# A change to a kernel

A Trainium2 kernel in raw Bass. Each change is traced through the code before it is run; then its result is given, and at the end why.

## The inputs

The reference program's inputs, by name, type and shape:

~~~text
L0_attn_x: float32 [2, 2048, 256]
L0_attn_qkv_w: float32 [768, 256]
L0_attn_qkv_b: float32 [768]
L0_attn_out_w: float32 [256, 256]
L0_attn_out_b: float32 [256]
L0_ffn_router_w0: float32 [256, 32]
L0_ffn_wg0: float32 [32, 256, 128]
L0_ffn_wu0: float32 [32, 256, 128]
L0_ffn_wd0: float32 [32, 128, 256]
L0_ffn_router_w1: float32 [256, 32]
L0_ffn_wg1: float32 [32, 256, 128]
L0_ffn_wu1: float32 [32, 256, 128]
L0_ffn_wd1: float32 [32, 128, 256]
L1_attn_Wq: float32 [256, 256]
L1_attn_Wk: float32 [256, 256]
L1_attn_Wv: float32 [256, 256]
L1_attn_Wb: float32 [256, 16]
L1_attn_Wg: float32 [256, 16]
L1_attn_Wo: float32 [256, 256]
L1_attn_bo: float32 [256]
L1_attn_ln1_g: float32 [256]
L1_attn_ln1_b: float32 [256]
L1_attn_ln2_g: float32 [256]
L1_attn_ln2_b: float32 [256]
L1_attn_w1: float32 [256, 1024]
L1_attn_b1: float32 [1024]
L1_attn_w2: float32 [1024, 256]
L1_attn_b2: float32 [256]
L1_ffn_norm_g: float32 [256]
L1_ffn_norm_b: float32 [256]
L1_ffn_slot_g: float32 [256]
L1_ffn_slot_b: float32 [256]
L1_ffn_scale: float32 [1]
L1_ffn_slot_embeds: float32 [16, 64, 256]
L1_ffn_Wg: float32 [16, 256, 512]
L1_ffn_bg: float32 [16, 512]
L1_ffn_Wu: float32 [16, 256, 512]
L1_ffn_bu: float32 [16, 512]
L1_ffn_Wd: float32 [16, 512, 256]
L1_ffn_bd: float32 [16, 256]
~~~

## The kernel

This version passes the check below. Parts that the changes do not touch are left out, as marked.

~~~python
from contextlib import ExitStack
import numpy as np
import concourse.bass as bass
from concourse import mybir
F32 = mybir.dt.float32
BF16 = mybir.dt.bfloat16
I32 = mybir.dt.int32
U32 = mybir.dt.uint32
ALU = mybir.AluOpType
ACT = mybir.ActivationFunctionType
X = mybir.AxisListType.X
P = 128
D = 256
# ... lines 14 to 18 left out
ST = S // P
H = 16
HD = D // H
EPS = 1e-5
class Steps:
    def __init__(self, sem, per=1, ahead=2):
        self.sem, self.per, self.ahead = sem, per, ahead
    def prime(self, eng):
        eng.sem_inc(self.sem, self.per * self.ahead)
    def at(self, t, j=None):
        return t * self.per + (self.ahead * self.per + (self.per if j is None else j))
    def before(self, t, back=None):
        back = self.ahead if back is None else back
        return t * self.per + (self.ahead - back + 1) * self.per
class Transfers:
    def __init__(self, sems, per=1, soft=False):
        self.sems, self.per, self.primed, self.ring = sems, per, 0 if soft else 32, len(sems)
    def prime(self, eng):
        for s in self.sems:
            eng.sem_inc(s, 32 * self.per)
    def at(self, t, p):
        step = 32 // self.ring
        return t * (step * self.per) + (self.primed + 32 - step * p) * self.per
# ... lines 42 to 45 left out
    def before(self, t, p):
        return t * (16 * self.per) + (32 - 16 * p) * self.per
def hold(eng, gate):
    eng.sem_inc(gate, 1)
# ... lines 50 to 64 left out
class Semaphores:
# ... lines 66 to 71 left out
    def take(self, name, soft=False):
        if soft:
            return self.lasting.enter_context(self.nc.semaphore(name))
# ... lines 75 to 79 left out
            def _(sp):
                for sem in self.taken:
                    sp.sem_clear(sem)
        self.ctx.close()
        self.taken = []
class Phase:
    def __init__(self, nc, name, sems):
        self.nc, self.name, self.sems, self.ctx = nc, name, sems, ExitStack()
# ... lines 88 to 92 left out
    def sb(self, name, shape, dt=F32):
        return self.ctx.enter_context(self.nc.sbuf_tensor(f"{self.name}_{name}", shape, dt))
    def ps(self, name, shape, dt=F32):
        return self.ctx.enter_context(self.nc.psum_tensor(f"{self.name}_{name}", shape, dt))
    def sem(self, name, soft=False):
        return self.sems.take(f"{self.name}_{name}", soft)
    def steps(self, name, per=1, ahead=2):
        return Steps(self.sem(name), per, ahead)
# ... lines 101 to 106 left out
def identity(nc, ph, ident):
    zeroed, made = ph.sem("ident_zeroed"), ph.sem("ident_made")
    with nc.Block() as block:
        @block.gpsimd
        def _(pool):
            pool.memset(ident[:, :], 0.0).then_inc(zeroed, 1)
            pool.wait_ge(zeroed, 1)
            pool.affine_select(out=ident[:, :], in_=ident[:, :], compare_op=ALU.not_equal, fill=1.0,
                               base=0, pattern=[[-1, P]], channel_multiplier=1).then_inc(made, 1)
            pool.wait_ge(made, 1)
GT = 4
GP = GT * P
# ... lines 119 to 142 left out
def phase_qkv(nc, sems, x, qkv_w, qkv_b, rope, qk_sb, v_sb, ident):
# ... lines 144 to 148 left out
    with Phase(nc, "qkv", sems) as ph:
# ... lines 150 to 165 left out
        gate = ph.sem("gate")
        w_in_landed = ph.sem("w_in_landed")
        consts_in = ph.sem("consts_in")
        set_up = ph.sem("set_up")
# ... lines 170 to 174 left out
        turned = ph.steps("turned", KD)
# ... lines 176 to 180 left out
        block = ph.block()
# ... lines 182 to 195 left out
        def _(v):
# ... lines 197 to 199 left out
            def normalise(t, p):
                v.wait_ge(x_landed.sems[p], x_landed.at(t, p))
                v.wait_ge(turned.sem, turned.before(t))
                hold(v, gate)
                layer_norm(v, t, norm, roots, x_in[:, p], xn[:, p], stats, mv, veps[:, :], rstd, gate)
            def rotate(t, p):
# ... lines 206 to 221 left out
                v.tensor_tensor(out[:, :, :, 0:HE], prod[:, 0, :, :, :], prod[:, 1, :, :, :],
                                ALU.subtract).then_inc(first_half.sem, 1)
            staged(v, N, normalise, rotate)
        @block.gpsimd
        def _(pool):
            roots.prime(pool)
            second_half.prime(pool)
            pool.memset(neg_half[:, :], -0.5).then_inc(set_up, 1)
            pool.wait_ge(set_up, 1)
# ... lines 231 to 247 left out
        def _(pe):
# ... lines 249 to 258 left out
            def turn_and_project(t, p):
                pe.wait_ge(norm.sem, norm.at(t))
                pe.wait_ge(xn_t_ready.sem, xn_t_ready.before(t, 1))
                for k in range(KD):
                    for i in range(GT):
                        mm = pe.transpose(ps_t[k][:, i * P:(i + 1) * P], xn[:, p, i, k * P:(k + 1) * P], ident[:, :])
                    mm.then_inc(turned.sem, 1)
# ... lines 266 to 275 left out
        def _(act):
            w_kept.prime(act)
            xn_t_ready.prime(act)
            for c in range(WC):
                act.wait_ge(w_turned.sem, w_turned.at(c))
                nc.scalar.copy(w_t[:, :, c * P:(c + 1) * P],
                               ps_t[c % 2][:, 0:D].rearrange("q (k n) -> q k n", k=KD)).then_inc(w_kept.sem, 1)
            def keep(t, p):
                act.wait_ge(projected.sem, projected.before(t, 1))
                for k in range(KD):
# ... lines 286 to 292 stand in the diff
    W = 512
    CH = S // W
    NH = 2
    GK = 4
    VW = 32
    STEPS = S // W * (ST // GK)
# ... lines 299 to 311 stand in the diff
        rest = ph.sb("rest", [P, 2, ST, HD])
        k_t = ph.sb("k_t", [P, 2, S], BF16)
        q_t = ph.sb("q_t", [P, 2, S], BF16)
        prob = ph.sb("prob", [P, RING, 2, W])
        v_h = ph.sb("v_h", [P, 2, ST, VW])
        o_t = ph.sb("o_t", [P, W])
# ... lines 318 to 343 stand in the diff
        o_kept = ph.steps("o_kept", CH)
        o_turned = ph.steps("o_turned", CH)
        o_summed = ph.steps("o_summed", CH)
# ... lines 347 to 402 stand in the diff
                pool.wait_ge(o_summed.sem, o_summed.at(n, chunk + 1))
# ... lines 404 to 613 stand in the diff
            out = o_sb[:, :, :].rearrange("q n (h d) -> q (n h) d", h=H)
            v.tensor_tensor(out, out, sums[:, :, :].rearrange("q n h -> q (n h)").unsqueeze(2).to_broadcast([P, NT * H, HD]),
                            ALU.mult).then_inc(divided, 1)
E = 32
G = 2
GE = G * E
TOPK = 2
HID = 128
SLOT_TILES = T * TOPK // P + E
SLOTS = SLOT_TILES * P
def phase_route(nc, sems, x, o_sb, out_w, out_b, routers, x1_sb, xn_sb, lg_sb, top_val, top_idx, ident):
    N = NT // GT
    with Phase(nc, "route", sems) as ph:
# ... lines 627 to 646 left out
        gate = ph.sem("gate")
# ... lines 648 to 655 left out
        o_turned = ph.steps("o_turned", KD)
# ... lines 657 to 665 left out
        block = ph.block()
# ... lines 667 to 693 left out
        def _(pe):
# ... lines 695 to 702 left out
            def project(t, p):
                pe.wait_ge(copied.sem, copied.at(t))
                pe.wait_ge(o_t_ready.sem, o_t_ready.before(t, 1))
                for k in range(KD):
                    for i in range(GT):
                        mm = pe.transpose(ps_o[k][:, i * P:(i + 1) * P], o_c[:, p, i, k * P:(k + 1) * P], ident[:, :])
                    mm.then_inc(o_turned.sem, 1)
# ... lines 710 to 730 left out
        def _(act):
# ... lines 732 to 737 left out
            def fetch(t, p):
                act.wait_ge(o_turned.sem, o_turned.before(t))
                hold(act, gate)
                nc.scalar.copy(flat(o_c[:, p, :, :]), flat(o_sb[:, bass.ds(t * GT, GT), :])).then_inc(copied.sem, 1)
            def keep_o(t, p):
                act.wait_ge(projected.sem, projected.before(t, 1))
                for k in range(KD):
                    act.wait_ge(o_turned.sem, o_turned.at(t, k + 1))
                    nc.scalar.copy(turn_t[:, 0, k, :], ps_o[k][:, :]).then_inc(o_t_ready.sem, 1)
# ... lines 747 to 787 left out
def phase_slots(nc, sems, lg_sb, top_val, top_idx, weight, pos, tile_expert):
    TE = SLOT_TILES + 1
    with Phase(nc, "slots", sems) as ph:
# ... lines 791 to 795 left out
        before = ph.sb("before", [P, NT + 1, GE], BF16)
# ... lines 797 to 813 left out
        step = ph.sem("step")
# ... lines 815 to 817 left out
        block = ph.block()
# ... lines 819 to 909 left out
        def _(act):
            act.wait_ge(step, n["shifted"])
            nc.scalar.activation(work[:, :, :, :], work[:, :, :, :], ACT.Exp).then_inc(exped, 1)
            nc.scalar.activation(gap[:, :, :, :], gap[:, :, :, :], ACT.Exp).then_inc(exped, 1)
# ... lines 914 to 943 left out
def zero_slots(nc, sp, zeros, slots_x, slots_y, zeroed):
    rows = slots_x.shape[0]
    view = slots_x.rearrange("(n p r) c -> n p (r c)", p=P, r=2)
    for n in range(rows // (2 * P)):
        sp.dma_start(view[n], zeros[:, 0:2 * D]).then_inc(zeroed, 16)
    for g in range(G):
        end = (g + 1) * (SLOTS + P)
        sp.dma_start(slots_y[end - P:end, :], zeros[:, 0:D]).then_inc(zeroed, 16)
ZEROINGS = G * (SLOTS + P) // (2 * P) + G
# ... lines 953 to 971 left out
        gate = ph.sem("gate")
        down_landed = ph.sem("down_landed")
        x_landed = ph.transfers("x_landed")
        turned = ph.steps("turned", ahead=2 * GT)
# ... lines 976 to 984 left out
        block = ph.block()
# ... lines 986 to 1010 left out
        def _(pool):
            if g == 0:
                for to in range(G):
                    scatter_tokens(pool, to, xn_sb, pos, slots_x, scattered[to])
                pool.wait_ge(scattered[G - 1], 16 * SCATTERS)
# ... lines 1016 to 1108 left out
        gate = ph.sem("gate")
        consts_in = ph.sem("consts_in")
        set_up = ph.sem("set_up")
# ... lines 1112 to 1121 left out
        kept = ph.steps("kept", 2)
        turned = ph.steps("turned", KD)
# ... lines 1124 to 1131 left out
        block = ph.block()
# ... lines 1133 to 1320 left out
        gate = ph.sem("gate")
# ... lines 1322 to 1334 left out
        block = ph.block()
# ... lines 1336 to 1525 left out
        gate = ph.sem("gate")
# ... lines 1527 to 1535 left out
        block = ph.block()
# ... lines 1537 to 1651 left out
            def keep(t, p):
                act.wait_ge(summed.sem, summed.at(t))
                act.wait_ge(stored.sems[p], stored.before(t, p))
                for b in range(B):
                    nc.scalar.copy(o_out[:, p, b, :].rearrange("q (h w v) -> q h w v", h=H, w=VQ),
                                   ps[p][:, :].rearrange("q (v w b h) -> q b h w v", v=V4, w=VQ, b=B)[:, b]).then_inc(o_ready.sem, 1)
# ... lines 1658 to 1671 left out
        o_t = ph.sb("o_t", [P, 2, KD, GP])
# ... lines 1673 to 1689 left out
        gate = ph.sem("gate")
        consts_in = ph.sem("consts_in")
        set_up = ph.sem("set_up")
# ... lines 1693 to 1696 left out
        o_turned = ph.steps("o_turned", KD)
        o_kept = ph.steps("o_kept", KD)
# ... lines 1699 to 1715 left out
        block = ph.block()
# ... lines 1717 to 1897 left out
        gate = ph.sem("gate")
        consts_in = ph.sem("consts_in")
        set_up = ph.sem("set_up")
        fetched = ph.steps("fetched")
        turned = ph.steps("turned")
        kept = ph.steps("kept", KD)
# ... lines 1904 to 1908 left out
        block = ph.block()
# ... lines 1910 to 1920 left out
        def _(act):
            fetched.prime(act)
            def fetch(t, p):
                act.wait_ge(turned.sem, turned.before(t))
                hold(act, gate)
                nc.scalar.copy(flat(xs[:, p]), flat(xf_sb[:, bass.ds(t * GT, GT), :])).then_inc(fetched.sem, 1)
            staged(act, N, fetch)
# ... lines 1928 to 1936 left out
            def turn(t, p):
                pe.wait_ge(fetched.sem, fetched.at(t))
                turn_from(xs[:, p], t, p)
# ... lines 1940 to 1949 left out
            def keep(t, p):
                v.wait_ge(turned.sem, turned.at(t))
                for k in range(KD):
                    hold(v, gate)
                    v.tensor_copy(xf_t[:, k, bass.ds(t * GP, GP)], ps[p][:, k, :]).then_inc(kept.sem, 1)
# ... lines 1955 to 1997 left out
        gate = ph.sem("gate")
        fetched = ph.steps("fetched")
        logits = ph.steps("logits", TB)
        kept = ph.steps("kept", TB)
# ... lines 2002 to 2008 left out
        block = ph.block()
# ... lines 2010 to 2036 left out
            def turn(t, p, b):
                pe.wait_ge(widened.sem, widened.at(t))
                pe.wait_ge(rows_kept.sem, rows_kept.before(t))
                for i in range(2):
                    mm = spread_column(pe, ps_r[p][:, i * P:(i + 1) * P], wide[:, p, i, :], ident)
                mm.then_inc(spread.sem, 1)
# ... lines 2043 to 2062 left out
            def find_max(t, p, b):
                v.wait_ge(kept.sem, kept.at(t))
                hold(v, gate)
                v.tensor_reduce(max_col[:, p, :], logit[:, p, :, :].rearrange("q i c -> q (i c)"), X, ALU.max).then_inc(maxima.sem, 1)
                v.wait_ge(maxima.sem, maxima.at(t, 1))
                v.wait_ge(widened.sem, widened.before(t))
                v.tensor_scalar(neg_col[:, p, :], max_col[:, p, :], -1.0, None, ALU.mult).then_inc(maxima.sem, 1)
# ... lines 2070 to 2077 left out
            def keep(t, p, b):
                act.wait_ge(sums.sem, sums.before(t))
                for i in range(TB):
                    act.wait_ge(logits.sem, logits.at(t, i + 1))
                    nc.scalar.copy(logit[:, p, i, :], ps[i][:, :]).then_inc(kept.sem, 1)
# ... lines 2083 to 2109 left out
        gate = ph.sem("gate")
# ... lines 2111 to 2120 left out
        block = ph.block()
# ... lines 2122 to 2202 left out
RING = 4
# ... lines 2204 to 2208 left out
def phase_soft_experts(nc, sems, slots, bias_cols, buffers, weights, landed, bd, slots_out, logit, logits_t, logits_in):
    wg_sb, wu_sb, wd_sb = buffers
    with Phase(nc, "sexp", sems) as ph:
        bd_sb = ph.sb("bd_sb", [P, JT, D])
        cols = ph.sb("cols", [P, 2, 2, FT])
# ... lines 2214 to 2218 left out
        gate = ph.sem("gate")
# ... lines 2220 to 2225 left out
        kept = ph.steps("kept", B)
        block = ph.block()
# ... lines 2228 to 2240 left out
        def _(pool):
            fetched.prime(pool)
            def fetch(t, p):
                pool.wait_ge(hiddens.sem, hiddens.before(t))
                hold(pool, gate)
                pool.tensor_copy(cols[:, p, :, :], bias_cols[:, :, bass.ds(t, 1), :].rearrange("q i a f -> q i (a f)")).then_inc(fetched.sem, 1)
            staged(pool, SE, fetch)
# ... lines 2248 to 2283 left out
        def _(v):
# ... lines 2285 to 2295 left out
            def keep(t, p):
                own = slice(p * SPE, (p + 1) * SPE)
                v.wait_ge(down.sem, down.at(t))
                for b in range(B):
                    hold(v, gate)
                    tile = bass.ds((t - p) * (D // 2), D)
                    v.tensor_tensor(slots_out[own, b].rearrange("q j d -> q (j d)")[:, tile], ps_o[p][own, b, :],
                                    bd_sb[own].rearrange("q j d -> q (j d)")[:, tile], ALU.add).then_inc(kept.sem, 1)
            staged(v, SE, multiply, keep)
def phase_soft_combine(nc, sems, x_sb, logit, logits_t, logits_in, slots_out, token_neg_max, token_inv_sum, out, ident):
# ... lines 2306 to 2308 left out
    with Phase(nc, "scomb", sems) as ph:
# ... lines 2310 to 2316 left out
        gate = ph.sem("gate")
# ... lines 2318 to 2326 left out
        block = ph.block()
# ... lines 2328 to 2345 left out
        def _(pool):
            widened.prime(pool)
            def widen(t, p):
                pool.wait_ge(spread.sem, spread.before(t))
                hold(pool, gate)
                pool.tensor_copy(wide[:, p, :, :], token_neg_max[:, bass.ds(t * GT, GT)].unsqueeze(2).to_broadcast([P, GT, P])).then_inc(widened.sem, 1)
            staged(pool, N, widen)
        @block.tensor
        def _(pe):
            for s in (spread, mixed):
                s.prime(pe)
            def turn(t, p, b):
                pe.wait_ge(widened.sem, widened.at(t))
                pe.wait_ge(row_kept.sem, row_kept.before(t, 1))
                for i in range(GT):
                    mm = spread_column(pe, ps_r[:, i * P:(i + 1) * P], wide[:, p, i, :], ident)
                mm.then_inc(spread.sem, 1)
# ... lines 2363 to 2372 left out
        def _(act):
            for s in (row_kept, inv_kept, exps):
                s.prime(act)
            def keep(t, p, b):
                act.wait_ge(spread.sem, spread.at(t))
                act.wait_ge(shifts.sem, shifts.before(t))
                nc.scalar.copy(row[:, p, :], ps_r[:, :]).then_inc(row_kept.sem, 1)
            def exponent(t, p, b):
                act.wait_ge(summed.sem, summed.before(t))
                hold(act, gate)
                nc.scalar.copy(inv[:, p, :], token_inv_sum[:, bass.ds(t * GT, GT)]).then_inc(inv_kept.sem, 1)
# ... lines 2384 to 2408 left out
def two_layers(nc, t, out):
    scratch = {}
    for name, shape in (("slots_x", [G * (SLOTS + P), D]), ("slots_y", [G * (SLOTS + P), D]), ("proj", [T, PW]),
                        ("rec1", [NBK, B, H, REC1]), ("rec2", [NBK, VQ, B, H, REC2]), ("delta_out", [T, D]), ("logits_t", [NT // GT, JT, P, GP])):
        scratch[name] = nc.dram_tensor(name, shape, F32, kind="Internal").ap()
    slots_x, slots_y, proj, rec1, rec2, delta_out, logits_t = scratch.values()
# ... lines 2415 to 2418 left out
    with ExitStack() as sems, ExitStack() as whole:
        def held(ctx, name, shape, dt=F32):
            return ctx.enter_context(nc.sbuf_tensor(name, shape, dt))
        set_up, zeroed = [sems.enter_context(nc.semaphore(n)) for n in ("set_up", "zeroed")]
        scattered = [sems.enter_context(nc.semaphore(f"scattered{g}")) for g in range(G)]
        w_landed = [sems.enter_context(nc.semaphore(f"w_landed{g}")) for g in range(G)]
        ident = held(whole, "ident", [P, P])
        ident_bf = held(whole, "ident_bf", [P, P], BF16)
        layer = sems.enter_context(Semaphores(nc, sems))
        with Phase(nc, "id", layer) as ph:
            identity(nc, ph, ident)
        z_sb = held(whole, "z_sb", [P, NT, D])
        with ExitStack() as ctx:
            qk_sb = held(ctx, "qk_sb", [P, NT, 2 * D])
            v_sb = held(ctx, "v_sb", [P, NT, D])
            zeros = held(ctx, "zeros", [P, 2 * D])
            phase_qkv(nc, layer, x, t["L0_attn_qkv_w"], t["L0_attn_qkv_b"], t["rope"], qk_sb, v_sb, ident)
            with nc.Block() as block:
                @block.vector
                def _(v):
# ... lines 2439 to 2453 stand in the diff
        tile_expert = held(whole, "tile_expert", [1, G, SLOT_TILES + 1], U32)
        with ExitStack() as ctx:
            w_gu = held(ctx, "w_gu", [P, KD, E, 2, HID])
            experts = [[t[f"L0_ffn_{n}{g}"] for n in ("wg", "wu", "wd")] for g in range(G)]
            with nc.Block() as block:
                @block.sync
                def _(sp):
                    load_gate_up(sp, w_gu, *experts[0][:2], w_landed[0])
            with ExitStack() as routed:
# ... lines 2463 to 2465 left out
                phase_route(nc, layer, x, z_sb, t["L0_attn_out_w"], t["L0_attn_out_b"],
                            [t[f"L0_ffn_router_w{g}"] for g in range(G)], x_sb, z_sb, lg_sb, top_val, top_idx, ident)
                phase_slots(nc, layer, lg_sb, top_val, top_idx, weight, pos, tile_expert)
            w_d = held(ctx, "w_d", [P, E, D])
            for g in range(G):
                phase_experts(nc, layer, g, w_gu, w_d, experts[g], w_landed[g], z_sb, pos, scattered,
                              slots_x, slots_y, tile_expert, ident)
        phase_combine(nc, layer, x_sb, z_sb, weight, pos, slots_y, attn1("Wq", "Wk", "Wv"), attn1("Wb", "Wg"),
                      *attn1("ln1_g", "ln1_b"), proj, ident)
        layer.clear()
        phase_blocks(nc, layer, proj, rec1, rec2)
        phase_chain(nc, layer, rec1, rec2, delta_out, ident)
# ... lines 2478 to 2487 left out
        with ExitStack() as ctx:
# ... lines 2489 to 2494 left out
                def _(sp):
                    for e in range(RING):
                        load_soft_expert(sp, e, e, buffers, weights, landed)
            with ExitStack() as dispatching:
                neg_max = held(dispatching, "neg_max", [P, B * NS])
# ... lines 2500 to 2522 left out
~~~

## The check

Each version is built for the chip and then run in the instruction-level simulator with its race detector on. The run must end, and the outputs must be finite and agree with the reference within bounds. A version can fail by a data race, a semaphore race, a deadlock, NaN or inf, wrong values, a read of memory that it has not written, or a refusal by the build. The simulator fills memory that was never written with NaN and refuses most reads of bytes that still belong to an earlier tile. The race detector takes semaphore waits and drains, with what follows from them, as order. Queue order serves between TensorE's matmuls and transposes, except in the row-tile case below; on another engine it does not order a compute instruction's write after an earlier compute instruction's read, whatever the distance. It also counts as data races, when nothing orders them, two engines on one PSUM bank and 32-partition quadrant, reads included; two matmuls from different row tiles of one tiling mode into one bank and quadrant; and two Pool instructions in which different Q7 cores both read or both write the same 16 partitions, the cores being counted from each operand's start partition. A wait on an engine's compute instruction covers its earlier compute instructions. Most reads of SBUF or PSUM bytes last written under another tensor's name are refused, padding included.

## Change 1, to the kernel above

~~~diff
--- before.py
+++ after.py
@@ -286,7 +286,7 @@
                     act.wait_ge(turned.sem, turned.at(t, k + 1))
                     nc.scalar.copy(xn_t[:, k, :], ps_t[k][:, :]).then_inc(xn_t_ready.sem, 1)
             staged(act, N, keep)
-def phase_attention(nc, sems, qk_sb, v_sb, o_sb, ident, ident_bf):
+def phase_attention(nc, sems, qk_sb, v_sb, o_sb, ident, ident_bf, zeros, slots_x, slots_y, zeroed):
     PARTS = 3
     PAIRS = 6 * HD
     ROWS = PAIRS + PARTS
@@ -299,13 +299,13 @@
     GS = ST // GK
     WT = W // P
     TG = 1024 // P
-    GR = ST // TG
     RING = 4
     SCALE = float(HD) ** -0.5
-    LATE = 1
-    SEEK = STEPS - LATE - 1
-    share = [ST * CH * (j + 1) // SEEK for j in range(-1, SEEK)]
-    plan = [[]] * LATE + [list(range(a, b)) for a, b in zip(share, share[1:])] + [[]]
+    KINDS = 4
+    ITEMS = ST * CH
+    UI = ITEMS // CH
+    QI = UI // GS
+    LEAD = 6
     with Phase(nc, "att", sems) as ph:
         k_stack = ph.sb("k_stack", [P, 2, ST, ROWS], BF16)
         q_stack = ph.sb("q_stack", [P, 2, ST, PAIRS], BF16)
@@ -318,26 +318,27 @@
         o_sum = ph.sb("o_sum", [P, 2, WT, HD + 1])
         sums = ph.sb("sums", [P, NT, H])
         maxes = ph.sb("maxes", [P, 2, ST, CH])
-        neg_max = ph.sb("neg_max", [P, ST])
-        max_rest = ph.sb("max_rest", [P, ST])
-        max_parts = ph.sb("max_parts", [P, ST, 4], BF16)
+        neg_max = ph.sb("neg_max", [P, 2, WT])
+        max_rest = ph.sb("max_rest", [P, 2, WT])
+        max_parts = ph.sb("max_parts", [P, 2, WT, 4], BF16)
         ps_m = [ph.ps(f"ps_m{i}", [P, W]) for i in range(2)]
         ps_s = [ph.ps(f"ps_s{i}", [P, 2 * W]) for i in range(NH)]
         ps_o = ph.ps("ps_o", [P, W])
         ps_tro = ph.ps("ps_tr", [P, W])
         ps_tr = ps_tro[:, :].bitcast(BF16)
-        ps_mtr = [ps_m[i][:, :].bitcast(BF16) for i in range(2)]
         set_up = ph.sem("set_up")
         split_k = ph.steps("split_k", 6)
         split_q = ph.steps("split_q", 6)
         v_copied = ph.steps("v_copied")
         gate = ph.sem("gate")
-        turned = ph.steps("turned", 3 * GR)
-        kept = ph.steps("kept", 2 * GR)
-        max_kept = ph.steps("max_kept", GR)
-        max_scores = ph.steps("max_scores", ST * CH)
-        reduced = ph.steps("reduced", ST * CH)
-        max_split = ph.steps("max_split", 5)
+        turned = ph.steps("turned", KINDS)
+        kept = ph.steps("kept", KINDS)
+        max_scores = ph.steps("max_scores", ITEMS)
+        reduced = ph.steps("reduced", ITEMS)
+        max_found = ph.steps("max_found", CH)
+        max_split = ph.steps("max_split", 4 * CH)
+        max_turned = ph.steps("max_turned", CH)
+        max_kept = ph.steps("max_kept", CH)
         scores = ph.steps("scores", STEPS * NH)
         expd = ph.steps("expd", STEPS * NH)
         pv = ph.steps("pv", STEPS)
@@ -347,56 +348,95 @@
         o_out = ph.steps("o_out", 2 * CH)
         divided = ph.sem("divided")
         block = ph.block()
-        def heads(eng, turn):
-            with eng.Fori(0, H - 1) as h:
-                turn(h * 2, h, 0, False)
-                turn(h * 2 + 1, h, 1, False)
-            turn(2 * H - 2, H - 1, 0, False)
-            turn(2 * H - 1, H - 1, 1, True)
+        def heads(step):
+            def head(n, h, p, left):
+                for j in range(2, STEPS):
+                    step(n, h, p, j, left, False)
+                for j in range(2):
+                    step(n + 1, h + p, 1 - p, j, left - 1, False)
+            def rounds(eng):
+                for j in range(2):
+                    step(0, 0, 0, j, 2, True)
+                with eng.Fori(0, H - 1) as h:
+                    head(h * 2, h, 0, 2)
+                    head(h * 2 + 1, h, 1, 2)
+                head(2 * H - 2, H - 1, 0, 1)
+                head(2 * H - 1, H - 1, 1, 0)
+            return rounds
+        def previous(n, c):
+            return (n, c - 1) if c else (n - 1, CH - 1)
+        def following(n, p, c):
+            return (n, p, c + 1) if c + 1 < CH else (n + 1, 1 - p, 0)
+        def item(n, p, j, q):
+            i = QI * (j + LEAD) + q
+            return (n, p, i) if i < ITEMS else (n + 1, 1 - p, i - ITEMS)
+        @block.sync
+        def _(sp):
+            zero_slots(nc, sp, zeros, slots_x, slots_y, zeroed)
+            sp.wait_ge(zeroed, 16 * ZEROINGS)
         @block.gpsimd
         def _(pool):
             split_k.prime(pool)
             split_q.prime(pool)
             v_copied.prime(pool)
             o_out.prime(pool)
+            max_split.prime(pool)
             pool.wait_ge(set_up, 4)
-            def split(n, h, p):
-                tiles = slice(p * ST, (p + 1) * ST)
-                k = qk_sb[:, tiles, bass.ds(h * HD + D, HD)]
-                q = qk_sb[:, tiles, bass.ds(h * HD, HD)]
-                ks = k_stack[:, p, :, 0:PAIRS].rearrange("q n (s e) -> q n s e", e=HD)
+            def split_queries(n, h, p):
+                q = qk_sb[:, p * ST:(p + 1) * ST, bass.ds(h * HD, HD)]
                 qs = q_stack[:, p, :, :].rearrange("q n (s e) -> q n s e", e=HD)
                 pool.wait_ge(turned.sem, turned.before(n))
                 hold(pool, gate)
+                pool.tensor_copy(qs[:, :, 0, :], q).then_inc(split_q.sem, 1)
+                pool.wait_ge(split_q.sem, split_q.at(n, 1))
+                hold(pool, gate)
+                pool.tensor_tensor(rest[:, 1, :, :], q, qs[:, :, 0, :], ALU.subtract).then_inc(split_q.sem, 1)
+                pool.wait_ge(split_q.sem, split_q.at(n, 2))
+                hold(pool, gate)
+                pool.tensor_copy(qs[:, :, 1, :], rest[:, 1, :, :]).then_inc(split_q.sem, 1)
+                pool.wait_ge(split_q.sem, split_q.at(n, 3))
+                hold(pool, gate)
+                pool.tensor_tensor(qs[:, :, 5, :], rest[:, 1, :, :], qs[:, :, 1, :], ALU.subtract).then_inc(split_q.sem, 1)
+                pool.tensor_copy(qs[:, :, 2:4, :], qs[:, :, 0:2, :]).then_inc(split_q.sem, 1)
+                pool.tensor_copy(qs[:, :, 4, :], qs[:, :, 0, :]).then_inc(split_q.sem, 1)
+            def split_keys(n, h, p):
+                k = qk_sb[:, p * ST:(p + 1) * ST, bass.ds(h * HD + D, HD)]
+                ks = k_stack[:, p, :, 0:PAIRS].rearrange("q n (s e) -> q n s e", e=HD)
+                pool.wait_ge(turned.sem, turned.before(n))
+                hold(pool, gate)
                 pool.tensor_copy(ks[:, :, 0, :], k).then_inc(split_k.sem, 1)
-                pool.tensor_copy(qs[:, :, 0, :], q).then_inc(split_q.sem, 1)
                 pool.wait_ge(split_k.sem, split_k.at(n, 1))
                 hold(pool, gate)
                 pool.tensor_tensor(rest[:, 0, :, :], k, ks[:, :, 0, :], ALU.subtract).then_inc(split_k.sem, 1)
-                pool.wait_ge(split_q.sem, split_q.at(n, 1))
-                hold(pool, gate)
-                pool.tensor_tensor(rest[:, 1, :, :], q, qs[:, :, 0, :], ALU.subtract).then_inc(split_q.sem, 1)
                 pool.wait_ge(split_k.sem, split_k.at(n, 2))
                 hold(pool, gate)
                 pool.tensor_copy(ks[:, :, 2, :], rest[:, 0, :, :]).then_inc(split_k.sem, 1)
-                pool.wait_ge(split_q.sem, split_q.at(n, 2))
-                hold(pool, gate)
-                pool.tensor_copy(qs[:, :, 1, :], rest[:, 1, :, :]).then_inc(split_q.sem, 1)
                 pool.wait_ge(split_k.sem, split_k.at(n, 3))
                 hold(pool, gate)
                 pool.tensor_tensor(ks[:, :, 4, :], rest[:, 0, :, :], ks[:, :, 2, :], ALU.subtract).then_inc(split_k.sem, 1)
                 pool.tensor_copy(ks[:, :, 1:6:4, :], ks[:, :, 0:1, :].to_broadcast([P, ST, 2, HD])).then_inc(split_k.sem, 1)
                 pool.tensor_copy(ks[:, :, 3, :], ks[:, :, 2, :]).then_inc(split_k.sem, 1)
-                pool.wait_ge(split_q.sem, split_q.at(n, 3))
-                hold(pool, gate)
-                pool.tensor_tensor(qs[:, :, 5, :], rest[:, 1, :, :], qs[:, :, 1, :], ALU.subtract).then_inc(split_q.sem, 1)
-                pool.tensor_copy(qs[:, :, 2:4, :], qs[:, :, 0:2, :]).then_inc(split_q.sem, 1)
-                pool.tensor_copy(qs[:, :, 4, :], qs[:, :, 0, :]).then_inc(split_q.sem, 1)
             def copy_v(n, h, p):
                 tiles = slice(p * ST, (p + 1) * ST)
                 pool.wait_ge(pv.sem, pv.before(n))
                 hold(pool, gate)
                 pool.tensor_copy(v_h[:, p, :, 0:HD], v_sb[:, tiles, bass.ds(h * HD, HD)]).then_inc(v_copied.sem, 1)
+            def split_max(n, p, c):
+                u = c % 2
+                neg, part, left_over = neg_max[:, u, :], max_parts[:, u, :, :], max_rest[:, u, :]
+                pool.wait_ge(max_found.sem, max_found.at(n, c + 1))
+                pool.wait_ge(max_turned.sem, max_turned.at(n, c - 1))
+                hold(pool, gate)
+                pool.tensor_copy(part[:, :, 0], neg).then_inc(max_split.sem, 1)
+                pool.wait_ge(max_split.sem, max_split.at(n, 4 * c + 1))
+                hold(pool, gate)
+                pool.tensor_tensor(left_over, neg, part[:, :, 0], ALU.subtract).then_inc(max_split.sem, 1)
+                pool.wait_ge(max_split.sem, max_split.at(n, 4 * c + 2))
+                hold(pool, gate)
+                pool.tensor_copy(part[:, :, 1], left_over).then_inc(max_split.sem, 1)
+                pool.wait_ge(max_split.sem, max_split.at(n, 4 * c + 3))
+                hold(pool, gate)
+                pool.tensor_tensor(part[:, :, 2], left_over, part[:, :, 1], ALU.subtract).then_inc(max_split.sem, 1)
             def keep_sum(n, h, p, chunk):
                 tiles = slice(p * ST + chunk * WT, p * ST + (chunk + 1) * WT)
                 part = o_sum[:, chunk % 2, :, :]
@@ -404,210 +444,217 @@
                 hold(pool, gate)
                 pool.tensor_copy(o_sb[:, tiles, bass.ds(h * HD, HD)], part[:, :, 0:HD]).then_inc(o_out.sem, 1)
                 pool.tensor_copy(sums[:, tiles, bass.ds(h, 1)], part[:, :, HD:HD + 1]).then_inc(o_out.sem, 1)
-            def turn(n, h, p, last):
-                ahead = not (isinstance(n, int) and n + 2 >= 2 * H)
-                if ahead:
-                    split(n + 2, h + 1, p)
-                for chunk in range(CH):
-                    keep_sum(n, h, p, chunk)
-                if ahead:
-                    copy_v(n + 2, h + 1, p)
+            def step(n, h, p, j, left, first):
+                c, g = divmod(j, GS)
+                if g != 1:
+                    return
+                if left >= 0 and (c + 1 < CH or left >= 1):
+                    split_max(*following(n, p, c))
+                if c:
+                    keep_sum(n, h, p, c - 1)
+                elif not first:
+                    keep_sum(n - 1, h + p - 1, 1 - p, CH - 1)
+                    if left >= 1:
+                        copy_v(n + 1, h + p, 1 - p)
+                if c == 0 and left >= 2:
+                    split_queries(n + 2, h + 1, p)
+                if c == 1 and left >= 2:
+                    split_keys(n + 2, h + 1, p)
             for n in range(2):
-                split(n, 0, n)
+                split_queries(n, 0, n)
+                split_keys(n, 0, n)
                 copy_v(n, 0, n)
-            heads(pool, turn)
+            split_max(0, 0, 0)
+            heads(step)(pool)
         @block.tensor
         def _(pe):
             turned.prime(pe)
             max_scores.prime(pe)
+            max_turned.prime(pe)
             scores.prime(pe)
             pv.prime(pe)
             o_turned.prime(pe)
             pe.wait_ge(set_up, 4)
-            def turn_group(n, p, g, outs):
-                kind, g0 = divmod(g, GR)
-                if g == 0:
-                    pe.wait_ge(split_k.sem, split_k.at(n))
-                if g == GR:
-                    pe.wait_ge(split_q.sem, split_q.at(n))
-                if g == 2 * GR:
-                    pe.wait_ge(max_split.sem, max_split.at(n))
-                if kind < 2:
-                    bank = ps_mtr[g % 2]
-                    pe.wait_ge(reduced.sem, reduced.at(n - 1))
-                    pe.wait_ge(kept.sem, kept.at(n, g - 1))
-                else:
-                    bank = ps_tr
-                    pe.wait_ge(max_kept.sem, max_kept.at(n, g0))
-                    pe.wait_ge(o_summed.sem, o_summed.at(n - 1, outs))
-                for j in range(TG):
-                    tile = g0 * TG + j
-                    if kind == 0:
-                        mm = pe.transpose(bank[0:ROWS, j * P:(j + 1) * P], k_stack[:, p, tile, :], ident_bf[:, :])
-                    elif kind == 1:
-                        mm = pe.transpose(bank[0:PAIRS, j * P:(j + 1) * P], q_stack[:, p, tile, :], ident_bf[:, :])
-                    else:
-                        mm = pe.transpose(bank[PAIRS:ROWS, j * P:(j + 1) * P], max_parts[:, tile, 0:PARTS], ident_bf[:, :])
+            def turn_queries(n, p, g):
+                pe.wait_ge(split_q.sem, split_q.at(n))
+                for i in range(TG):
+                    mm = pe.transpose(ps_tr[0:PAIRS, i * P:(i + 1) * P], q_stack[:, p, g * TG + i, :], ident_bf[:, :])
                 mm.then_inc(turned.sem, 1)
+            def turn_keys(n, p, g):
+                pe.wait_ge(split_k.sem, split_k.at(n))
+                for i in range(TG):
+                    mm = pe.transpose(ps_tr[0:ROWS, i * P:(i + 1) * P], k_stack[:, p, g * TG + i, :], ident_bf[:, :])
+                mm.then_inc(turned.sem, 1)
+            def turn_max(n, p, c):
+                pe.wait_ge(max_split.sem, max_split.at(n, 4 * c + 4))
+                for i in range(WT):
+                    mm = pe.transpose(ps_tr[PAIRS:ROWS, i * P:(i + 1) * P], max_parts[:, c % 2, i, 0:PARTS], ident_bf[:, :])
+                mm.then_inc(max_turned.sem, 1)
+            def turn_output(n, chunk):
+                pe.wait_ge(o_kept.sem, o_kept.at(n, chunk + 1))
+                for i in range(WT):
+                    mm = pe.transpose(ps_tro[:, i * P:(i + 1) * P], o_t[:, i * P:(i + 1) * P], ident[:, :])
+                mm.then_inc(o_turned.sem, 1)
             def first_pass(n, p, i):
                 tile, c = divmod(i, CH)
                 if i == 0:
-                    pe.wait_ge(kept.sem, kept.at(n))
+                    pe.wait_ge(kept.sem, kept.at(n, 3))
+                if i == ITEMS // 2:
+                    pe.wait_ge(kept.sem, kept.at(n, 4))
                 pe.wait_ge(reduced.sem, reduced.at(n, i - 1))
                 pe.matmul(ps_m[i % 2][:, :], q_t[0:PAIRS, p, tile * P:(tile + 1) * P],
                           k_t[0:PAIRS, p, c * W:(c + 1) * W], start=True, stop=True).then_inc(max_scores.sem, 1)
             def score(n, p, j, half):
-                if j == 0 and half == 0:
-                    pe.wait_ge(max_kept.sem, max_kept.at(n))
                 chunk, group = divmod(j, GS)
+                if group == 0 and half == 0:
+                    pe.wait_ge(max_kept.sem, max_kept.at(n, chunk + 1))
                 pe.wait_ge(expd.sem, expd.at(n, j * NH + half - NH + 1))
                 for i in range(2):
                     tile = group * GK + half * 2 + i
                     mm = pe.matmul(ps_s[half][:, i * W:(i + 1) * W], k_t[0:ROWS, p, tile * P:(tile + 1) * P],
                                    q_t[0:ROWS, p, chunk * W:(chunk + 1) * W], start=True, stop=True)
                 mm.then_inc(scores.sem, 1)
-            def against_v(n, p, j, half):
+            def against_v(n, p, j):
                 chunk, group = divmod(j, GS)
-                if j == 0 and half == 0:
+                if j == 0:
                     pe.wait_ge(v_copied.sem, v_copied.at(n))
-                if group == 0 and half == 0:
+                if group == 0:
                     pe.wait_ge(o_kept.sem, o_kept.at(n, chunk))
-                pe.wait_ge(expd.sem, expd.at(n, j * NH + half + 1))
-                for i in (2 * half, 2 * half + 1):
+                pe.wait_ge(expd.sem, expd.at(n, j * NH + NH))
+                for i in range(GK):
                     mm = pe.matmul(ps_o[i * VW:(i + 1) * VW, :], v_h[:, p, group * GK + i, :],
-                                   prob[:, (j * NH + half) % RING, i % 2, :],
+                                   prob[:, (j * NH + i // 2) % RING, i % 2, :],
                                    start=(group == 0), stop=(group == GS - 1), skip_group_check=True)
-                if half == NH - 1:
-                    mm.then_inc(pv.sem, 1)
-            def turn_output(n, chunk, groups):
-                pe.wait_ge(o_kept.sem, o_kept.at(n, chunk + 1))
-                pe.wait_ge(o_summed.sem, o_summed.at(n, chunk))
-                if groups:
-                    pe.wait_ge(max_kept.sem, max_kept.at(n + 1, groups))
-                for i in range(WT):
-                    mm = pe.transpose(ps_tro[:, i * P:(i + 1) * P], o_t[:, i * P:(i + 1) * P], ident[:, :])
-                mm.then_inc(o_turned.sem, 1)
-            def turn(n, h, p, last):
-                for j in range(STEPS):
-                    def seek(quarter):
-                        if not last:
-                            n_j = len(plan[j])
-                            for i in plan[j][n_j * quarter // 4:n_j * (quarter + 1) // 4]:
-                                first_pass(n + 1, 1 - p, i)
-                    for half in range(NH):
-                        if not last and j == 0:
-                            turn_group(n + 1, 1 - p, 2 * half, 0)
-                            turn_group(n + 1, 1 - p, 2 * half + 1, 0)
+                mm.then_inc(pv.sem, 1)
+            def step(n, h, p, j, left, first):
+                c, g = divmod(j, GS)
+                def seek(q):
+                    m, pm, i = item(n, p, j, q)
+                    if left >= (1 if j + LEAD >= STEPS else 0):
+                        first_pass(m, pm, i)
+                for half in range(NH):
+                    if left >= 0:
                         score(n, p, j, half)
-                        seek(half)
-                    if j % GS == 1 and j > GS:
-                        turn_output(n, j // GS - 1, 0)
-                    for half in range(NH):
-                        if j:
-                            against_v(n, p, j - 1, half)
-                        seek(NH + half)
-                for half in range(NH):
-                    if not last:
-                        turn_group(n + 1, 1 - p, 2 * GR + half, CH - 1)
-                    against_v(n, p, STEPS - 1, half)
-                turn_output(n, CH - 1, 0 if last else GR)
-            for g in range(2 * GR):
-                turn_group(0, 0, g, 0)
-            for i in range(ST * CH):
+                    seek(half)
+                if g == 1 and not (first and c == 0):
+                    if left >= 0:
+                        pe.wait_ge(max_kept.sem, max_kept.at(n, c + 1))
+                    turn_output(*previous(n, c))
+                if g == 2:
+                    pe.wait_ge(o_summed.sem, o_summed.at(n, c))
+                    if c < 2 and left >= 1:
+                        turn_keys(n + 1, 1 - p, c)
+                    if c == 2 and left >= 1:
+                        turn_queries(n + 1, 1 - p, 1)
+                    if c == 3 and left >= 2:
+                        turn_queries(n + 2, p, 0)
+                if g == 3 and (c + 1 < CH or left >= 1):
+                    if left >= 1 and (c + 1 < CH or left >= 2):
+                        pe.wait_ge(kept.sem, kept.at(n + 1, c + 2))
+                    turn_max(*following(n, p, c))
+                seek(2)
+                if j:
+                    if left >= 0:
+                        against_v(n, p, j - 1)
+                elif not first:
+                    against_v(n - 1, 1 - p, STEPS - 1)
+                seek(3)
+            turn_queries(0, 0, 0)
+            for g in range(2):
+                pe.wait_ge(kept.sem, kept.at(0, g + 1))
+                turn_keys(0, 0, g)
+            pe.wait_ge(kept.sem, kept.at(0, 3))
+            turn_queries(0, 0, 1)
+            for i in range(QI * LEAD):
                 first_pass(0, 0, i)
-            for g in range(2 * GR, 3 * GR):
-                turn_group(0, 0, g, 0)
-            heads(pe, turn)
+            pe.wait_ge(kept.sem, kept.at(0, 4))
+            turn_queries(1, 1, 0)
+            pe.wait_ge(kept.sem, kept.at(1, 1))
+            turn_max(0, 0, 0)
+            heads(step)(pe)
         @block.scalar
         def _(act):
+            kept.prime(act)
             max_kept.prime(act)
             expd.prime(act)
             o_kept.prime(act)
-            def keep_max(n, p, g):
-                act.wait_ge(turned.sem, turned.at(n, 2 * GR + g + 1))
-                cols = slice(g * TG * P, (g + 1) * TG * P)
-                nc.scalar.copy(q_t[PAIRS:ROWS, p, cols], ps_tr[PAIRS:ROWS, :]).then_inc(max_kept.sem, 1)
+            def keep_keys(n, p, g):
+                act.wait_ge(turned.sem, turned.at(n, 2 + g))
+                nc.scalar.copy(k_t[0:ROWS, p, g * TG * P:(g + 1) * TG * P], ps_tr[0:ROWS, :]).then_inc(kept.sem, 1)
+            def keep_queries(n, p, g):
+                act.wait_ge(turned.sem, turned.at(n, 1 + 3 * g))
+                nc.scalar.copy(q_t[0:PAIRS, p, g * TG * P:(g + 1) * TG * P], ps_tr[0:PAIRS, :]).then_inc(kept.sem, 1)
+            def keep_max(n, p, c):
+                act.wait_ge(max_turned.sem, max_turned.at(n, c + 1))
+                nc.scalar.copy(q_t[PAIRS:ROWS, p, c * W:(c + 1) * W], ps_tr[PAIRS:ROWS, 0:W]).then_inc(max_kept.sem, 1)
             def keep_output(n, chunk):
                 act.wait_ge(pv.sem, pv.at(n, (chunk + 1) * GS))
                 act.wait_ge(o_turned.sem, o_turned.at(n, chunk))
                 nc.scalar.copy(o_t[:, :], ps_o[:, :]).then_inc(o_kept.sem, 1)
-            def turn(n, h, p, last):
-                for j in range(STEPS):
+            def step(n, h, p, j, left, first):
+                c, g = divmod(j, GS)
+                if left >= 0:
                     for half in range(NH):
                         i = j * NH + half
                         act.wait_ge(scores.sem, scores.at(n, i + 1))
                         act.wait_ge(pv.sem, pv.at(n, j - RING // NH + 1))
                         nc.scalar.activation(prob[:, i % RING, :, :].rearrange("q a w -> q (a w)"), ps_s[half][:, :],
                                              ACT.Exp, scale=SCALE).then_inc(expd.sem, 1)
-                    if j % GS == 0 and j:
-                        keep_output(n, j // GS - 1)
-                if not last:
-                    for g in range(GR):
-                        keep_max(n + 1, 1 - p, g)
-                keep_output(n, CH - 1)
-            for g in range(GR):
-                keep_max(0, 0, g)
-            heads(act, turn)
+                if g == 0 and not (first and c == 0):
+                    keep_output(*previous(n, c))
+                if g == 2:
+                    if c < 2 and left >= 1:
+                        keep_keys(n + 1, 1 - p, c)
+                    if c == 2 and left >= 1:
+                        keep_queries(n + 1, 1 - p, 1)
+                    if c == 3 and left >= 2:
+                        keep_queries(n + 2, p, 0)
+                if g == 3 and (c + 1 < CH or left >= 1):
+                    keep_max(*following(n, p, c))
+            keep_queries(0, 0, 0)
+            for g in range(2):
+                keep_keys(0, 0, g)
+            keep_queries(0, 0, 1)
+            keep_queries(1, 1, 0)
+            keep_max(0, 0, 0)
+            heads(step)(act)
         @block.vector
         def _(v):
-            kept.prime(v)
             reduced.prime(v)
-            max_split.prime(v)
+            max_found.prime(v)
             o_summed.prime(v)
             v.memset(k_stack[:, 0, :, PAIRS:ROWS], 1.0).then_inc(set_up, 1)
             v.memset(k_stack[:, 1, :, PAIRS:ROWS], 1.0).then_inc(set_up, 1)
             v.memset(v_h[:, :, :, HD:VW], 0.0).then_inc(set_up, 1)
             v.wait_ge(set_up, 3)
             v.memset(v_h[:, :, :, HD:HD + 1], 1.0).then_inc(set_up, 1)
-            def keep(n, p, g):
-                kind, g0 = divmod(g, GR)
-                v.wait_ge(turned.sem, turned.at(n, g + 1))
-                cols = slice(g0 * TG * P, (g0 + 1) * TG * P)
-                if kind == 0:
-                    v.tensor_copy(k_t[0:ROWS, p, cols], ps_mtr[g % 2][0:ROWS, :]).then_inc(kept.sem, 1)
-                else:
-                    v.tensor_copy(q_t[0:PAIRS, p, cols], ps_mtr[g % 2][0:PAIRS, :]).then_inc(kept.sem, 1)
             def reduce(n, p, i):
                 tile, c = divmod(i, CH)
                 v.wait_ge(max_scores.sem, max_scores.at(n, i + 1))
                 v.tensor_reduce(maxes[:, p, tile, c:c + 1], ps_m[i % 2][:, :], X, ALU.max).then_inc(reduced.sem, 1)
-            def split_max(n, p):
-                v.wait_ge(reduced.sem, reduced.at(n))
-                v.tensor_reduce(neg_max[:, :], maxes[:, p, :, :], X, ALU.max, negate=True).then_inc(max_split.sem, 1)
-                v.wait_ge(max_split.sem, max_split.at(n, 1))
-                v.wait_ge(turned.sem, turned.at(n, 0))
-                v.tensor_copy(max_parts[:, :, 0], neg_max[:, :]).then_inc(max_split.sem, 1)
-                v.wait_ge(max_split.sem, max_split.at(n, 2))
-                v.tensor_tensor(max_rest[:, :], neg_max[:, :], max_parts[:, :, 0], ALU.subtract).then_inc(max_split.sem, 1)
-                v.wait_ge(max_split.sem, max_split.at(n, 3))
-                v.tensor_copy(max_parts[:, :, 1], max_rest[:, :]).then_inc(max_split.sem, 1)
-                v.wait_ge(max_split.sem, max_split.at(n, 4))
-                v.tensor_tensor(max_parts[:, :, 2], max_rest[:, :], max_parts[:, :, 1], ALU.subtract).then_inc(max_split.sem, 1)
-            def output(n, h, p, chunk):
+                if i % UI == UI - 1:
+                    find_max(n, p, i // UI)
+            def find_max(n, p, c):
+                v.wait_ge(reduced.sem, reduced.at(n, (c + 1) * UI))
+                v.wait_ge(max_split.sem, max_split.at(n, 4 * (c - 1)))
+                v.tensor_reduce(neg_max[:, c % 2, :], maxes[:, p, c * WT:(c + 1) * WT, :], X, ALU.max,
+                                negate=True).then_inc(max_found.sem, 1)
+            def output(n, chunk):
                 v.wait_ge(o_turned.sem, o_turned.at(n, chunk + 1))
                 v.wait_ge(o_out.sem, o_out.at(n, 2 * chunk - 2))
                 v.tensor_reduce(o_sum[:, chunk % 2, :, :],
                                 ps_tro[:, :].rearrange("q (t g e) -> q t e g", t=WT, g=GK)[:, :, 0:HD + 1, :],
                                 X, ALU.add).then_inc(o_summed.sem, 1)
-            def turn(n, h, p, last):
-                if not last:
-                    for g in range(2 * GR):
-                        keep(n + 1, 1 - p, g)
-                for j in range(STEPS):
-                    if not last:
-                        for i in plan[j]:
-                            reduce(n + 1, 1 - p, i)
-                    if not last and j == STEPS - 1:
-                        split_max(n + 1, 1 - p)
-                    if j % GS == 1 and j > GS:
-                        output(n, h, p, j // GS - 1)
-                output(n, h, p, CH - 1)
-            for g in range(2 * GR):
-                keep(0, 0, g)
-            for i in range(ST * CH):
+            def step(n, h, p, j, left, first):
+                c, g = divmod(j, GS)
+                if left >= (1 if j + LEAD >= STEPS else 0):
+                    for q in range(QI):
+                        reduce(*item(n, p, j, q))
+                if g == 1 and not (first and c == 0):
+                    output(*previous(n, c))
+            for i in range(QI * LEAD):
                 reduce(0, 0, i)
-            split_max(0, 0)
-            heads(v, turn)
+            heads(step)(v)
             v.wait_ge(o_out.sem, o_out.at(2 * H - 1))
             v.reciprocal(sums[:, :, :], sums[:, :, :]).then_inc(divided, 1)
             v.wait_ge(divided, 1)
@@ -2439,15 +2486,7 @@
                     v.tensor_copy(ident_bf[:, :], ident[:, :]).then_inc(set_up, 1)
                     v.memset(zeros[:, :], 0.0).then_inc(set_up, 1)
                     v.wait_ge(set_up, 2)
-                @block.sync
-                def _(sp):
-                    sp.wait_ge(set_up, 2)
-                    zero_slots(nc, sp, zeros, slots_x, slots_y, zeroed)
-            phase_attention(nc, layer, qk_sb, v_sb, z_sb, ident, ident_bf)
-            with nc.Block() as block:
-                @block.sync
-                def _(sp):
-                    sp.wait_ge(zeroed, 16 * ZEROINGS)
+            phase_attention(nc, layer, qk_sb, v_sb, z_sb, ident, ident_bf, zeros, slots_x, slots_y, zeroed)
         x_sb = held(whole, "x_sb", [P, NT, D])
         weight = held(whole, "weight", [P, NT, G, TOPK])
         pos = held(whole, "pos", [P, NT, G, TOPK], U32)
~~~

### Trace

1. Inventory, in the diff's order.
- Signature: `phase_attention` gains `zeros, slots_x, slots_y, zeroed`.
- Constants: `plan` goes; `KINDS`, `ITEMS`, `UI`, `QI` and `LEAD` come.
- Buffers: `neg_max`, `max_rest` and `max_parts` shrink to two slots of `WT`. `ps_mtr` goes, so all bf16 transposes land in `ps_tr`.
- Semaphores: `turned` and `kept` count 4 per head. `max_found`, `max_turned` and `max_kept` count CH. `max_split` counts 4*CH.
- `heads` now takes a step and runs j=2..15 of n, then j=0,1 of n+1. The sync engine does the zeroing inside the phase.
- Pool: the split is divided into queries and keys, and `split_max` arrives.
- PE: four turn functions and a new step. ACT: takes the keeping of keys and queries too. Vector: `find_max` and `output`.
- Caller: the separate zeroing blocks go.

2. Sizes. The definition of S is left out. The code turns exactly two key groups of `TG`=8 tiles, so ST=16 and S=2048. Then CH=4, GS=4, STEPS=16, ITEMS=64, UI=16, QI=4, WT=4. There are 2*H=32 heads n, with p=n%2. `Steps.at(t,j)` is t*per+2*per+j, and `before(t)` equals `at(t-2)`.

3. Prologue, PE against ACT. PE turns q(0) group 0 and ACT keeps it (kept 1). Keys 0 and 1 follow behind `kept.at(0, 1)` and `kept.at(0, 2)`, and q group 1 waits for `kept.at(0, 3)`. Items 0..23 follow; item 0 waits for kept 3. Then come `kept.at(0, 4)`, `turn_queries(1, 1, 0)`, `kept.at(1, 1)` and `turn_max(0, 0, 0)`. The last needs `max_split.at(0, 4)`, which Pool gives after `max_found.at(0, 1)`, reached at item 15. ACT's keep order is the same. The start moves.

4. Does the single bank `ps_tr` get overwritten while it is read, in head 0?
- j=2: PE waits `o_summed.at(0, 0)`=8, which is primed, and turns keys of head 1. The `max_kept.at(0, 1)` waited at score j=0 covers the former reader.
- j=3: it waits `kept.at(1, 2)`, then turns max chunk 1.
- j=5: it waits `max_kept.at(0, 2)`, then turns the output of chunk 0.
- j=6: it waits `o_summed.at(0, 1)`, then turns keys 1.
Each reader is waited for, so no bank conflict appears here.

5. Do the max slots hold? `find_max` for c waits `max_split.at(n, 4 * (c - 1))`, so the Pool reads of chunk c-2 are over. `split_max` waits `max_turned.at(n, c - 1)`, so PE has read chunk c-2 from `max_parts`. For chunk 1, PE needs items up to 31. Steps j=0 and j=1 issue 24..27 and 28..31, before the wait at j=3. Both double buffers are closed by those waits.

6. `q_t` and `k_t`. `keep_queries(n+2, p, 0)` at j=14 writes columns 0..1023 of slot p, while the scores of chunk 3 read columns 1536 and up. ACT has already waited the scores of chunks 0 and 1. Keys of n+1 go to slot 1-p, whose scores belong to the finished n-1. No overlap.

7. Output path in head 0. ACT at j=4 waits `pv.at(0, 4)`; PE issues `against_v(0, 0, 3)` in its step 4, after the scores ACT needs. PE's `against_v` for j=4 waits `o_kept.at(0, 1)`. This advances. The zeroing reads `zeros` after the vector block waited `set_up` 2, and sync waits `16 * ZEROINGS` in the phase, so that move is ordered.

8. Which `left` does each guarded call receive? `rounds` first calls `step(0, 0, 0, j, 2, True)` for j=0,1. Inside `Fori` it calls `head(h * 2, h, 0, 2)` and `head(h * 2 + 1, h, 1, 2)`. In `head`, j=2..15 carry `left`=2, but j=0,1 of the next head run as `step(n + 1, h + p, 1 - p, j, left - 1, False)`, so with 1. Every j=1 step after head 0 has `left` at most 1.

9. Does any guard want `left >= 2` at j=0 or 1? Pool's step returns unless g==1, so it acts at j=1,5,9,13. `split_keys` is under `c == 1 and left >= 2`, at j=5, where `left` is 2. `split_queries` is under `c == 0 and left >= 2`, at j=1.
- Head 0, j=1: `left`=2, so `split_queries(2, 1, 0)` is issued.
- Head 1, j=1: reached from `head(0, 0, 0, 2)` with `left`=1. `split_queries(3, ...)` is not issued.
- Head 2, j=1: reached from `head(1, 0, 1, 2)` with `left`=1; again not issued.
- A middle trip, h=7: heads 15 and 16 at j=1 both get 1.
- Last: head 30 gets 1, head 31 gets 0, and the step with n=32 gets -1.
Queries are therefore split only for heads 0, 1 and 2.

10. Does something wait for the missing splits? `split_q` has per 6 and is primed with 12. Heads 0, 1 and 2 add 18, so it stops at 30. PE at j=14 (c=3, g=2) with `left >= 2` calls `turn_queries(n + 2, p, 0)`, which waits `split_q.at(n + 2)`.
- n=0: `at(2)` = 12+12+6 = 30, met.
- n=1: j=14 runs in `head(1, 0, 1, 2)` with `left`=2, so the call is made. `at(3)` = 18+12+6 = 36, never met.
No other printed line increments `split_q`; the six increments all sit in `split_queries`.

11. Can Pool still arrive there some other way? Its remaining j=1 calls all carry `left` 1 or less, whatever the timing, so the increments are absent from the program. PE stops in head 1 at j=14. ACT then waits for `turned.at(3, 1)` in `keep_queries`, vector for max scores and Pool for `max_found`. Nothing releases them.

12. Weighing. Before that point, the PSUM bank sharing, the max slots and the operand rewrites are closed by waits. Pool reads and writes SBUF only. The Trainium skill's PSUM page bars it from PSUM, and `split_max` touches none. The phase shrinks its buffers, so space is no concern. The missing `split_queries` from head 3 on is certain on every schedule. The forecast is a hang: PE waiting for `split_q` 36 with the semaphore at 30.

Verdict before the run: it deadlocks (chance of passing: 3 in 100).

### Result

The version deadlocked.

~~~text
DeadlockException: Deadlock detected!
simulate(): machine quiescent with 23 timeline(s) still parked — deadlock:
  core 0 I-1454: parked on SemWait { wait: SyncWait { sync_type: semaphore, id: 133, ant_name: Some("att_max_found"), wait_mode: sem_ge_reg, wait_value: None, wait_reg: Some("Pool_tmp_1450") }, receive_overhead_ns: 8 }
  core 0 I-2915: parked on SemWait { wait: SyncWait { sync_type: semaphore, id: 126, ant_name: Some("att_split_q"), wait_mode: sem_ge_reg, wait_value: None, wait_reg: Some("PE_tmp_2912") }, receive_overhead_ns: 29 }
  core 0 I-4216: parked on SemWait { wait: SyncWait { sync_type: semaphore, id: 129, ant_name: Some("att_turned"), wait_mode: sem_ge_reg, wait_value: None, wait_reg: Some("Activation_tmp_4213") }, receive_overhead_ns: 8 }
[cut]
~~~

## Trying a fix

Steps 8 to 10 found it: I-2915 is PE parked on `att_split_q` (id 126), I-4216 ACT on `att_turned`, I-1454 Pool on `att_max_found`; the rest is cut. The repair must split where `left` still tells n+2's existence: at j=5, not j=1.

~~~diff
--- before.py
+++ after.py
@@ -457,5 +457,5 @@
                     if left >= 1:
                         copy_v(n + 1, h + p, 1 - p)
-                if c == 0 and left >= 2:
+                if c == 1 and left >= 2:
                     split_queries(n + 2, h + 1, p)
                 if c == 1 and left >= 2:
~~~

At j=5 `left` is 2 for heads 0 to 29, so heads 2 to 31 are each split once, before `turn_queries(n + 2, p, 0)` at j=14. The wait `turned.before(n + 2)` is already met there, so Pool gains no new blocking edge, and `rest` keeps separate halves for keys and queries. The other guards at j=0 and 1 ask only for `left` 0 or 1 and fit. The remaining risk is a fault in later heads that the hang hid. Chance of passing: 84 in 100.

The patched version passed the check.

The run confirms that the moved guard ends the deadlock and that no later fault shows in the simulator; the patched version was not run on a chip. The patch cures the fault: the missing increments are now issued, with no wait added or loosened. It gives up the early query split at j=1, so queries and keys are split in one step. The try's "must" is too strict about the place: at Pool's j=9 `left` is also 2 for heads 0 to 29, and that is still before the wait at j=14.

## Why change 1 failed

The rule is in the code: a `wait_ge` passes only if enough increments are issued. Before the change, Pool's `turn` called `split(n + 2, h + 1, p)` at the start of each head under `ahead`, which is false only for the last two heads, called outside the loop with plain integers. So heads 2 to 31 all had their queries split. A chip would hang too; the Trainium skill's page on debugging hangs names an unsatisfiable semaphore wait as a cause.

The trace in hindsight. Steps 8 to 10 decided it, with `left` followed across the rotation and `split_q` counted against its wait. Step 2 rests on the left-out value of S; ST=16 was inferred from the two key groups. The count of `split_q` does not depend on it. The deadlock does not test the closings in steps 4 to 7 for later heads; the patched version clears them for the simulator only.

To carry over. When a software-pipelined loop is rotated so that its first steps run from the previous trip with a lowered `left`, evaluate each `left` guard at those steps, and count the producer's increments against the consumer's waits for the first heads after the prologue.
